# A change to a kernel

A Trainium2 kernel in raw Bass. Each change is traced through the code before it is run; then its result is given, and at the end why.

## The inputs

From the reference program:

~~~python
kernel_name = 'mk_adaln_d1_jaxref_r8_2e1a45'
~~~

The reference program's inputs, by name, type and shape:

~~~text
L0_attn_hidden_states: float32 [1, 1024, 512]
L0_attn_w_qkv: float32 [512, 6144]
L0_attn_w_o: float32 [4096, 512]
L0_ffn_gate_qweight: int32 [64, 1376]
L0_ffn_gate_scales: float16 [4, 1376]
L0_ffn_gate_zeros: int32 [4, 172]
L0_ffn_up_qweight: int32 [64, 1376]
L0_ffn_up_scales: float16 [4, 1376]
L0_ffn_up_zeros: int32 [4, 172]
L0_ffn_down_qweight: int32 [172, 512]
L0_ffn_down_scales: float16 [11, 512]
L0_ffn_down_zeros: int32 [11, 64]
L0_c: float32 [1, 512]
L0_wmod: float32 [512, 3072]
~~~

## The kernel

This version passes the check below. Parts that the changes do not touch are left out, as marked.

~~~python
import numpy as np
import concourse.bass as bass
from concourse import mybir
F32 = mybir.dt.float32
F32R = mybir.dt.float32r
F16 = mybir.dt.float16
I32 = mybir.dt.int32
ALU = mybir.AluOpType
ACT = mybir.ActivationFunctionType
P = 128
S = 1024
H = 512
NH, NKV, D = 32, 8, 128
G = NH // NKV
NT = S // P
KT = H // P
HALF = 512
INTER = 1376
PACK = 8
NC_FULL, C_LAST = INTER // P, INTER % P
NCH = NC_FULL + 1
ROWS = P // PACK
MASKED = 1.0e30
EPS = 1e-5
PAIRS = NKV // 2
UNITS = 2 * NT
BLOCKS = NT * (NT + 1)
A, B = 0, 1
GATE_BANK = 3
MOD_BANK = 6
T_BANK, O_BANK, M_BANK = 4, 6, 7
USES = ([("q", A, g) for g in range(G - 1)] + [("k", A, 0), ("v", A, 0), ("v", B, 0), ("q", A, G - 1)]
        + [("q", A, g) for g in range(G)] + [("q", B, g) for g in range(G)] + [("k", B, 0)]
        + [("q", B, g) for g in range(G)])
NU = len(USES)
RING = 4
LAG = 2
NORM_PARTS = [[slice(0, 4), slice(4, 8)], [slice(0, 8)]]
NORM_PARTS_BEFORE = [0, 2]
FINB = 4
XNB = 4
LNF = 4
PT = 3
USE_QA1, USE_QB0, USE_KB, USE_QB1 = 7, 11, 15, 16
HEAD_GROUPS = ([("q", A, g, 0) for g in range(G - 1)]
               + [("k", A, 0, 0), ("v", A, 0, 0), ("v", A, 1, 0), ("q", A, G - 1, 0), ("v", A, 2, 0), ("v", A, 3, 0),
                  ("k", A, 0, 1)] + [("v", A, t, 0) for t in range(4, NT)])
HEAD_USES = [USES.index((kind, A, 0 if kind == "v" else n)) for kind, _hd, n, _half in HEAD_GROUPS]
HEAD_BANKS = (4, 5, 6)
SCORES_AFTER = [5, 7, 8, 9]
FILL = {}
for _i in range(G):
    FILL[(A, _i)] = [(int(_i == 0), ("q", A, _i, 1), USE_QA1 + _i)]
    FILL[(A, G + _i)] = [(0, ("q", B, _i, 0), USE_QB0 + _i)]
    FILL[(B, _i)] = [(int(_i == 0), ("q", B, _i, 1), USE_QB1 + _i)]
FILL[(A, NT - 1)] += [(2, ("k", B, 0, 0), USE_KB), (4, ("k", B, 0, 1), USE_KB)]
WO_AFTER = [9, 10, 11, 12]
WO_SLOTS = {(B, 0, 2): [0, 1], (B, 1, 0): [2], (B, 1, 1): [3]}
GROUPS = HEAD_GROUPS + [f[1] for hd in range(2) for i in range(NT) for f in FILL.get((hd, i), [])]
NG = len(GROUPS)
LAST_GROUP = []
for _u, (_k, _hd, _g) in enumerate(USES):
    _of = [n for n, (k, hd, m, half) in enumerate(GROUPS)
           if k == _k and (k == "v" or hd == _hd) and (k != "q" or m == _g)]
    if _k == "q":
        _of = [_of[0 if _u < USE_QA1 or _u in range(USE_QB0, USE_KB) else 1]]
    LAST_GROUP.append(max(_of))
def group_index(kind, hd, n, half):
    return GROUPS.index((kind, hd, n, half))
def block_index(hd, i, s):
    return hd * (BLOCKS // 2) + i * (i + 1) // 2 + s
def score_slots(hd, i):
    if hd == A and i == NT - 1:
        return [5, 6, 7, 7]
    return {0: [0, 0, 0, 0], 1: [0, 0, 1, 2], 4: [0, 1, 3, 4], 5: [0, 1, 3, 4], 6: [0, 2, 3, 5]}.get(i, [0, 1, 2, 3])
def wo_slot(hd, i):
    return i + 1
def slots(i):
    return range(i + 1 + LAG)
def uses_of(unit):
    return sorted({f[2] for f in FILL.get(unit, [])}) if unit else []
def next_unit(hd, i):
    if i + 1 < NT:
        return hd, i + 1
    return (B, 0) if hd == A else None
def group_bank(n):
    return HEAD_BANKS[n % len(HEAD_BANKS)] if n < len(HEAD_GROUPS) else M_BANK
def product_bank(n):
    return M_BANK if n < UNITS - 1 else 0
def score_width(i):
    return (i + 1) * P if i < 4 else (i + 1) * P // 2
def build(nc, x_in, w_qkv, w_o, qw, sc, zr, c_in, w_mod, sqrt_dist, head_table, ident_in, shift_in, out):
    at = [((nc.sbuf_base if not callable(nc.sbuf_base) else nc.sbuf_base()) + 63) // 64 * 64]
    def place(name, shape, dtype, offset=None):
        size = int(np.prod(shape[1:])) * mybir.dt.size(dtype)
        where = at[0] if offset is None else offset
        if offset is None:
            at[0] += (size + 31) // 32 * 32
        return nc.alloc_sbuf_tensor_at(name, shape, dtype, offset=where)
    x = place("x", [P, NT, H], F32)
    h_hi = place("h_hi", [P, KT, S], F32R)
# ... lines 102 to 144 left out
    wmod = place("wmod", [P, 3, KT, H], F32)
# ... lines 146 to 149 left out
    silu_b = place("silu_b", [P, KT, P], F32)
# ... lines 151 to 153 left out
    wmod2 = place("wmod2", [P, 3, KT, H], F32, base)
# ... lines 155 to 159 left out
    ln_f2 = place("ln_f2", [P, LNF, HALF], F32, ln_f2_at)
    xn2 = place("xn2", [P, XNB, H], F32, ln_f2_at - XNB * H * 4)
# ... lines 162 to 191 left out
    ps = nc.alloc_psum_tensor("ps", [P, 8, 512], F32)
    def r32(ap):
        return ap.bitcast(F32)
    sem = lambda name: nc.alloc_semaphore(name)
# ... lines 196 to 199 left out
    mod_loaded = [sem(f"mod_loaded{m}") for m in range(6)]
# ... lines 201 to 216 left out
    ln_f_done = sem("ln_f_done")
# ... lines 218 to 228 left out
    proj_done = sem("proj_done")
    proj_hi = sem("proj_hi")
    proj_split = sem("proj_split")
    s_done = sem("s_done")
# ... lines 233 to 243 left out
    y_done = sem("y_done")
    x_added = sem("x_added")
# ... lines 246 to 265 left out
    def alone(eng):
        eng.sem_inc(waits_passed, 1)
    def o_parts(n):
        return (o_hi, o_lo) if n < UNITS - 1 else (last_o_hi, last_o_lo)
    def d_parts(c):
        return (d_hi[:, c % 2, :], d_lo[:, c % 2, :]) if c < NCH - 1 else (last_d_hi, last_d_lo)
    W3 = w_qkv.rearrange("(k p) n -> p k n", p=P)
    def use_columns(u, it):
        kind, hd, g = USES[u]
        if kind == "q":
            return it * (2 * G * D) + (hd * G + g) * D
        return it * (2 * D) + (NH * D + (NKV * D if kind == "v" else 0) + hd * D)
    def h_lo_done(n, k):
        if n == 0:
            return h_lo_dve, k + 1
        return (h_lo_pool, k // 2 + 1) if k % 2 else (h_lo_dve, 2 * KT + k // 2 + 1)
    LN_BANK = lambda half, f: half * KT + f
    block = nc.Block()
    with block:
        @block.sync
        def _(sp):
            for t in range(NT):
                sp.dma_start(x[:, t, :], x_in[t * P:(t + 1) * P, :]).then_inc(x_in_sem[t], 16)
            wm = w_mod.rearrange("(k p) (m n) -> p m k n", p=P, m=6)
            sp.dma_start(table[:, :, :, :, :], head_table).then_inc(consts_loaded, 16)
            sp.dma_start(sdist[:, :], sqrt_dist).then_inc(consts_loaded, 16)
            with sp.Fori(0, PAIRS) as it:
                def load_wo(hd):
                    sp.wait_ge(wo_ready, (it * 2 + hd) * G + 1)
                    alone(sp)
                    rows = bass.ds(it * (2 * G * D) + hd * G * D, G * D)
                    sp.dma_start(wo_raw[:, :, :], w_o[rows, :].rearrange("(g p) n -> p g n", p=P)
                                 ).then_inc(wo_loaded, 16)
                for u in range(NU):
                    slot = u % RING
                    sp.wait_ge(w_ready, it * NU + (u + 1))
                    alone(sp)
                    sp.dma_start(w_raw[:, slot, :, :], W3[:, :, bass.ds(use_columns(u, it), P)]
                                 ).then_inc(w_loaded[slot], 16)
                    if u == 2:
                        load_wo(A)
                    if u == USE_QA1 + G:
                        load_wo(B)
            sp.wait_ge(s_done, PAIRS * UNITS * G)
            for j, m in enumerate((4, 3, 5)):
                sp.dma_start(wmod2[:, j, :, :], wm[:, m, :, :]).then_inc(mod_loaded[m], 16)
            sp.wait_ge(proj_done, PAIRS * NG + 1)
            sp.wait_ge(wo_ready, PAIRS * 2 * G + 1)
            sp.dma_start(shifts[:, :], shift_in).then_inc(shifts_loaded, 16)
            def load_gu(c, par, width, count):
                sp.wait_ge(wf_ready, count)
                alone(sp)
                for m in range(2):
                    cols = bass.ds(c * P, width)
                    for k in range(KT):
                        src = qw[m][k * ROWS:(k + 1) * ROWS, cols]
                        sp.dma_start(q4[:, par, m, k, 0:width],
# ... lines 323 to 334 left out
            def load_down(c):
                par, rows = c % 2, (ROWS if c < NC_FULL else C_LAST // PACK)
                sp.dma_start(qd[0:rows * PACK, par, :],
                             qw[2][c * ROWS:c * ROWS + rows, :].unsqueeze(1).to_broadcast([rows, PACK, H])
                             ).then_inc(d_loaded[par], 16)
                sp.dma_start(sd[:, par, :], sc[2][c:c + 1, :].to_broadcast([P, H])
                             ).then_inc(d_loaded[par], 16)
                sp.dma_start(zd[:, par, :], zr[2][c:c + 1, :].to_broadcast([P, H // PACK])
                             ).then_inc(d_loaded[par], 16)
            sp.wait_ge(x_added, PAIRS * UNITS + 1)
            for c in range(NCH):
                if c >= 2:
# ... lines 347 to 354 left out
        def _(pool):
            pool.sem_inc(w_ready, RING)
            def layer_norm(n, ln_f, half):
                for k in range(half * KT + 1, (half + 1) * KT, 2):
                    tok, f = slice(k // KT * HALF, (k // KT + 1) * HALF), k % KT
                    pool.wait_ge(h_hi_done, n * 2 * KT + k + 1)
                    pool.tensor_tensor(h_lo[:, f, tok], ln_f[:, k % LNF, :], r32(h_hi[:, f, tok]),
                                       ALU.subtract).then_inc(h_lo_pool, 1)
            with pool.Fori(0, PAIRS) as it:
                def scale_wo(hd, g):
                    pool.wait_ge(wo_loaded, it * 32 + (hd + 1) * 16)
                    pool.tensor_tensor(wo_raw[:, g, :], wo_raw[:, g, :], gate_a[:, :], ALU.mult
                                       ).then_inc(wo_scaled, 1)
                def split_use(u):
                    slot = u % RING
                    pool.wait_ge(w_loaded[slot], it * (NU // RING * 16) + (u // RING + 1) * 16)
                    pool.wait_ge(proj_done, it * NG + (LAST_GROUP[u - RING] + 2 if u >= RING else 1))
                    alone(pool)
                    pool.tensor_scalar(w_hi[:, slot, :, :], w_raw[:, slot, :, :], 1.0, 1.0, ALU.mult, ALU.mult
                                       ).then_inc(w_hi_done, 1)
                    pool.wait_ge(w_hi_done, it * NU + (u + 1))
                    pool.tensor_tensor(w_lo[:, slot, :, :], w_raw[:, slot, :, :], r32(w_hi[:, slot, :, :]),
                                       ALU.subtract).then_inc(w_ready, 1)
                def normalise(hd, i, g):
                    pool.wait_ge(inv_ready, it * (UNITS * G) + ((hd * NT + i) * G + g + 1))
                    alone(pool)
                    rows = probs[:, i % 2, g, 0:(i + 1) * P]
                    pool.tensor_scalar(rows, rows, inv[:, i % 2, g:g + 1], 1.0, ALU.mult, ALU.mult
                                       ).then_inc(normed, 1)
# ... lines 384 to 402 left out
            def lo_weights(n, m, par, width):
                pool.wait_ge(wf_hi, n + 1)
                pool.tensor_tensor(gu_lo[:, par, m, :, 0:width],
                                   wf[:, m, 0:KT * width].rearrange("p (k n) -> p k n", k=KT),
                                   r32(gu_hi[:, par, m, :, 0:width]), ALU.subtract).then_inc(wf_split, 1)
            def lo_activation(n, c, half, width):
                pool.wait_ge(act_hi, n + 1)
                tok = slice(half * HALF, (half + 1) * HALF)
                pool.tensor_tensor(t_lo[0:width, c, tok], act2[0:width, half, :], r32(t_hi[0:width, c, tok]),
                                   ALU.subtract).then_inc(act_split, 1)
# ... lines 413 to 415 left out
            def ffn_chunk(c, par, width, following):
                if following:
                    for m in range(2):
                        lo_weights((c + 1) * 2 + m, m, 1 - par, following)
                else:
                    lo_down(0)
                for half in range(2):
                    lo_activation(c * 2 + half, c, half, width)
            def lo_down(c):
                n = P if c < NC_FULL else C_LAST
                pool.wait_ge(wf_hi, 2 * NCH + c + 1)
                hi, lo = d_parts(c)
                pool.tensor_tensor(lo[0:n, :], wf[0:n, c % 2, :], r32(hi[0:n, :]), ALU.subtract
                                   ).then_inc(wf_split, 1)
# ... lines 430 to 435 left out
        def _(act):
# ... lines 437 to 439 left out
            for j, m in enumerate((1, 0)):
                act.dma_start(wmod[:, j, :, :], wm[:, m, :, :]).then_inc(mod_loaded[m], 16)
            act.wait_ge(c_loaded, 16)
            nc.scalar.activation(c_tmp[:, 0, :], c_col[:, :], ACT.Exp, scale=-1.0).then_inc(silu_exp, 1)
            def move_row(n, rows):
                act.wait_ge(mod_row_done, n + 1)
                nc.scalar.activation(rows[0:1, n % 2, :], ps[0:1, 4 + n % 2, :], ACT.Copy).then_inc(mod_row_moved, 1)
            def square_root(part, tiles):
                act.wait_ge(var_ready, part + 1)
                nc.scalar.activation(std[:, tiles], moments[:, tiles, 1], ACT.Sqrt, bias=eps_col[:, 0:1]
                                     ).then_inc(std_ready, 1)
            def layer_norm(n, scale_col, bias_col, ln_f, between=(None, None)):
                for k in range(2 * KT):
                    half, f = k // KT, k % KT
                    if f == 0 and between[half]:
                        between[half]()
                    if k == 0:
                        act.wait_ge(cols_ready, n + 1)
                    act.wait_ge(xn_moved, n * NT + (half + 1) * (NT // 2))
                    if k >= LNF:
                        act.wait_ge(*h_lo_done(n, k - LNF))
                    nc.scalar.activation(ln_f[:, k % LNF, :], ps[:, LN_BANK(half, f), :], ACT.Identity,
                                         scale=mod_cols[:, scale_col, f:f + 1],
                                         bias=mod_cols[:, bias_col, f:f + 1]).then_inc(ln_f_done, 1)
            move_row(0, mod_rows)
            square_root(0, NORM_PARTS[0][0])
            act.wait_ge(x_in_sem[NT - 1], 16)
            act.dma_start(wmod[:, 2, :, :], wm[:, 2, :, :]).then_inc(mod_loaded[2], 16)
            move_row(1, mod_rows)
            square_root(1, NORM_PARTS[0][1])
            layer_norm(0, 0, 1, ln_f)
            with act.Fori(0, PAIRS) as it:
                def project_hi(kind, hd, n, half):
                    G_i = group_index(kind, hd, n, half)
                    act.wait_ge(proj_done, it * NG + (G_i + 2))
                    bank = ps[:, group_bank(G_i), :]
                    tok = slice(half * HALF, (half + 1) * HALF)
                    if kind == "q":
                        ins = nc.scalar.activation(q_hi[:, n, tok], bank, ACT.Copy,
                                                   scale=consts[:, 0, hd, n:n + 1])
                    elif kind == "k":
                        ins = nc.scalar.activation(k_hi[:, tok], bank, ACT.Copy)
                    else:
                        ins = nc.scalar.activation(v_hi[:, :, n, :],
                                                   bank[:, 0:2 * D].rearrange("p (a d) -> p a d", a=2), ACT.Copy)
                    ins.then_inc(proj_hi, 1)
                def exponential(hd, i, g):
                    n = (hd * NT + i) * G + g
                    act.wait_ge(shift_ready, it * (UNITS * G) + (n + 1))
                    rows = probs[:, i % 2, g, 0:(i + 1) * P]
                    nc.scalar.activation(rows, rows, ACT.Exp, scale=consts[:, 2, hd, g:g + 1],
                                         bias=shift[:, i % 2, g:g + 1],
                                         accum_out=rowsum[:, i % 2, g:g + 1]).then_inc(exp_done, 1)
                def split_wo_hi(hd, g):
                    act.wait_ge(y_done, it * UNITS + (hd * NT + 1))
                    act.wait_ge(wo_scaled, it * (2 * G) + (hd * G + g + 1))
                    nc.scalar.activation(wo_hi[:, g, :], wo_raw[:, g, :], ACT.Copy).then_inc(wo_hi_done, 1)
                act.wait_ge(head_consts, it + 1)
                for j, grp in enumerate(HEAD_GROUPS):
                    project_hi(*grp)
                    if j - 1 in SCORES_AFTER:
                        exponential(A, 0, SCORES_AFTER.index(j - 1))
                    if j in WO_AFTER:
                        split_wo_hi(A, WO_AFTER.index(j))
                for hd in range(2):
                    for i in range(NT):
                        nxt = next_unit(hd, i)
                        waiting = []
                        for s in slots(i):
                            if s <= i:
                                b = block_index(hd, i, s)
                                act.wait_ge(t_done, it * BLOCKS + (b + 2))
                                act.wait_ge(pv_done, it * BLOCKS + (b + 1))
                                nc.scalar.activation(pt_hi[:, b % PT, :], ps[:, T_BANK + b % 2, :], ACT.Copy
                                                     ).then_inc(pt_hi_done, 1)
                            for g in waiting:
                                exponential(*nxt, g)
                            waiting = [g for g in range(G) if nxt and score_slots(hd, i)[g] == s]
                            for slot, grp, _u in FILL.get((hd, i), []):
                                if slot == s:
                                    project_hi(*grp)
                            for g in WO_SLOTS.get((hd, i, s), []):
                                split_wo_hi(hd, g)
                        for g in waiting:
                            exponential(*nxt, g)
                        n = hd * NT + i
                        act.wait_ge(pv_done, it * BLOCKS + (block_index(hd, i, i) + 1 + PT))
                        if n < UNITS - 1:
                            act.wait_ge(y_done, it * UNITS + (n + 1))
                        nc.scalar.activation(o_parts(n)[0][:, :], ps[:, O_BANK, :], ACT.Copy
                                             ).then_inc(o_hi_done, 1)
            def hi_weights(n, m, par, width):
                act.wait_ge(wf_ready, n + 5)
                if n >= 4:
                    act.wait_ge(up_done, n // 2 * 2 - 2)
                nc.scalar.activation(gu_hi[:, par, m, :, 0:width],
                                     wf[:, m, 0:KT * width].rearrange("p (k n) -> p k n", k=KT), ACT.Copy
                                     ).then_inc(wf_hi, 1)
            def ffn_chunk(c, par, width, following):
                for half in range(2):
                    n = c * 2 + half
                    act.wait_ge(gate_done, n + 1)
                    if n >= 1:
                        act.wait_ge(silu_done, n)
                    nc.scalar.activation(sig[0:width, :], ps[0:width, 2 * (n % 4), :], ACT.Sigmoid
                                         ).then_inc(sig_done, 1)
                    if half == 0 and following:
                        for m in range(2):
                            hi_weights((c + 1) * 2 + m, m, 1 - par, following)
                    elif half == 0:
                        hi_down(0)
                    act.wait_ge(act_ready, n + 1)
                    nc.scalar.activation(t_hi[0:width, c, half * HALF:(half + 1) * HALF],
                                         act2[0:width, half, :], ACT.Copy).then_inc(act_hi, 1)
            def hi_down(c):
                n = P if c < NC_FULL else C_LAST
                act.wait_ge(wf_ready, 4 + 2 * NCH + c + 1)
                if 2 <= c < NCH - 1:
                    act.wait_ge(d_used, c - 1)
                nc.scalar.activation(d_parts(c)[0][0:n, :], wf[0:n, c % 2, :], ACT.Copy).then_inc(wf_hi, 1)
            move_row(2, mod_rows2)
            square_root(2, NORM_PARTS[1][0])
            move_row(3, mod_rows2)
            layer_norm(1, 2, 3, ln_f2, (lambda: hi_weights(0, 0, 0, P), lambda: hi_weights(1, 1, 0, P)))
            for c in range(NC_FULL):
                ffn_chunk(c, c % 2, P, P if c + 1 < NC_FULL else C_LAST)
            ffn_chunk(NC_FULL, 0, C_LAST, 0)
            for c in range(1, NCH):
                hi_down(c)
            for t in range(NT):
                act.wait_ge(y2_done, t + 1)
                if t >= 2:
                    act.wait_ge(fin_step, t - 1)
                nc.scalar.activation(o16[:, t % 2, :], ps[:, t, :], ACT.Copy).then_inc(o16_done, 1)
        @block.vector
        def _(dve):
# ... lines 576 to 579 left out
            dve.sem_inc(o_split, 1)
            dve.sem_inc(x_added, 1)
            dve.sem_inc(wf_ready, 4)
            dve.memset(eps_col[:, :], EPS).then_inc(silu_step, 1)
# ... lines 584 to 589 left out
            dve.wait_ge(silu_step, 4)
            dve.tensor_copy(silu_b[:, :, :], silu_c[:, :].unsqueeze(2).to_broadcast([P, KT, P])
                            ).then_inc(silu_ready, 1)
            def statistics(t):
                dve.bn_stats(stats[:, t, :], x[:, t, :]).then_inc(stat_step, 1)
            def aggregate(tiles, count):
                dve.wait_ge(stat_step, count)
                for t in range(tiles.start, tiles.stop):
                    dve.bn_aggr(moments[:, t, :], stats[:, t, :]).then_inc(stat_step, 1)
                count += tiles.stop - tiles.start
                dve.wait_ge(stat_step, count)
                dve.sem_inc(var_ready, 1)
                return count
            def clamp(gate, size, value, count):
                dve.scalar_tensor_tensor(out=size, in0=value, scalar=-1.0, in1=value, op0=ALU.mult, op1=ALU.max
                                         ).then_inc(gate_step, 1)
                dve.wait_ge(gate_step, count + 1)
                dve.tensor_scalar(size, size, 0.25, None, ALU.max).then_inc(gate_step, 1)
                dve.tensor_scalar(value, value, 0.0, 2.0, ALU.is_ge, ALU.mult).then_inc(gate_step, 1)
                dve.wait_ge(gate_step, count + 3)
                dve.scalar_tensor_tensor(out=gate, in0=value, scalar=-1.0, in1=size, op0=ALU.add,
                                         op1=ALU.mult).then_inc(gate_step, 1)
            def normalise_rows(n, half, xn):
                for t in range(half * 4, half * 4 + 4):
                    if t >= XNB:
                        dve.wait_ge(xn_moved, n * NT + t - XNB + 1)
                    dve.tensor_scalar(xn[:, t % XNB, :], x[:, t, :], moments[:, t, 0:1], rstd[:, t:t + 1],
                                      ALU.subtract, ALU.mult).then_inc(xn_ready, 1)
            def split_rows(n, half, ln_f):
                tok = slice(half * HALF, (half + 1) * HALF)
                for f in range(KT):
                    k = half * KT + f
                    dve.wait_ge(ln_f_done, n * 2 * KT + k + 1)
                    dve.tensor_copy(h_hi[:, f, tok], ln_f[:, k % LNF, :]).then_inc(h_hi_done, 1)
                    if n == 0 or k % 2 == 0:
                        dve.wait_ge(h_hi_done, n * 2 * KT + k + 1)
                        dve.tensor_tensor(h_lo[:, f, tok], ln_f[:, k % LNF, :], r32(h_hi[:, f, tok]),
                                          ALU.subtract).then_inc(h_lo_dve, 1)
            def inverse_std(tiles, part, count):
                dve.wait_ge(std_ready, part + 1)
                dve.reciprocal(rstd[:, tiles], std[:, tiles]).then_inc(stat_step, 1)
                dve.wait_ge(stat_step, count + 1)
                return count + 1
            count = 0
# ... lines 634 to 650 left out
            dve.wait_ge(mod_done, 2)
            dve.tensor_copy(g_tmp[:, 0, :], ps[:, GATE_BANK, :]).then_inc(gate_row, 1)
            dve.wait_ge(gate_row, 1)
            clamp(gate_a[:, :], g_tmp[:, 1, :], g_tmp[:, 0, :], 2)
# ... lines 655 to 657 left out
            with dve.Fori(0, PAIRS) as it:
                def project_lo(kind, hd, n, half):
                    G_i = group_index(kind, hd, n, half)
                    dve.wait_ge(proj_hi, it * NG + (G_i + 1))
                    bank = ps[:, group_bank(G_i), :]
                    tok = slice(half * HALF, (half + 1) * HALF)
                    if kind == "q":
                        ins = dve.scalar_tensor_tensor(out=q_lo[:, n, tok], in0=bank,
                                                       scalar=consts[:, 0, hd, n:n + 1],
                                                       in1=r32(q_hi[:, n, tok]), op0=ALU.mult, op1=ALU.subtract)
                    elif kind == "k":
                        ins = dve.tensor_tensor(k_lo[:, tok], bank, r32(k_hi[:, tok]), ALU.subtract)
                    else:
                        ins = dve.tensor_tensor(v_lo[:, :, n, :],
                                                bank[:, 0:2 * D].rearrange("p (a d) -> p a d", a=2),
                                                r32(v_hi[:, :, n, :]), ALU.subtract)
                    ins.then_inc(proj_split, 1)
                def bias_and_minimum(hd, i, g, blocks_before):
                    n = (hd * NT + i) * G + g
                    dve.wait_ge(s_done, it * (UNITS * G) + (n + 1))
                    dve.wait_ge(t_done, it * BLOCKS + (blocks_before + 1))
                    alone(dve)
                    w, wb = (i + 1) * P, score_width(i)
                    nb, bank = w // wb, 2 * (g % 2)
                    dve.tensor_tensor_reduce(
                        out=probs[:, i % 2, g, 0:w].rearrange("p (b n) -> p b n", b=nb),
                        in0=ps[:, bank:bank + nb, 0:wb],
                        in1=sdist[:, S - w:S].rearrange("p (b n) -> p b n", b=nb),
                        scale=1.0, scalar=3.0e38, op0=ALU.add, op1=ALU.min,
                        accum_out=low[:, i % 2, g:g + 1]).then_inc(s_biased, 1)
                    dve.wait_ge(s_biased, it * (UNITS * G) + (n + 3))
                    dve.tensor_tensor(shift[:, i % 2, g:g + 1], low[:, i % 2, g:g + 1],
                                      consts[:, 1, hd, g:g + 1], ALU.mult).then_inc(shift_ready, 1)
                def invert(hd, i, g):
                    dve.wait_ge(exp_done, it * (UNITS * G) + ((hd * NT + i) * G + g + 1))
                    dve.reciprocal(inv[:, i % 2, g:g + 1], rowsum[:, i % 2, g:g + 1]).then_inc(inv_ready, 1)
                def add_product(n):
                    i = n % NT
                    if n > NT:
                        dve.wait_ge(x_added, it * UNITS + (n + 1))
                        statistics(i - 1)
                    dve.wait_ge(y_done, it * UNITS + (n + 2))
                    dve.tensor_tensor(x[:, i, :], ps[:, product_bank(n), :], x[:, i, :], ALU.add
                                      ).then_inc(x_added, 1)
                dve.tensor_copy(consts[:, :, :, :], table[:, bass.ds(it, 1), :, :, :].rearrange(
                    "p a c h g -> p (a c) h g")).then_inc(head_consts, 1)
                dve.wait_ge(head_consts, it + 1)
                def split_wo_lo(hd, g):
                    dve.wait_ge(wo_hi_done, it * (2 * G) + (hd * G + g + 1))
                    dve.tensor_tensor(wo_lo[:, g, :], wo_raw[:, g, :], r32(wo_hi[:, g, :]), ALU.subtract
                                      ).then_inc(wo_ready, 1)
                for j, grp in enumerate(HEAD_GROUPS):
                    project_lo(*grp)
                    if j in WO_AFTER:
                        split_wo_lo(A, WO_AFTER.index(j))
                    if j in SCORES_AFTER:
                        bias_and_minimum(A, 0, SCORES_AFTER.index(j), 0)
                    if j - 2 in SCORES_AFTER:
                        invert(A, 0, SCORES_AFTER.index(j - 2))
                for hd in range(2):
                    for i in range(NT):
                        nxt = next_unit(hd, i)
                        waiting, exps = [], []
                        for s in slots(i):
                            if s <= i:
                                b = block_index(hd, i, s)
                                dve.wait_ge(pt_hi_done, it * BLOCKS + (b + 1))
                                dve.tensor_tensor(pt_lo[:, b % PT, :], ps[:, T_BANK + b % 2, :],
                                                  r32(pt_hi[:, b % PT, :]), ALU.subtract).then_inc(pt_split, 1)
                            if nxt:
                                fresh = [g for g in range(G) if score_slots(hd, i)[g] == s]
                                for g in fresh:
                                    bias_and_minimum(*nxt, g, block_index(hd, i, 0))
                                for g in waiting:
                                    invert(*nxt, g)
                                waiting = fresh
                            for slot, grp, _u in FILL.get((hd, i), []):
                                if slot == s:
                                    project_lo(*grp)
                            if s == wo_slot(hd, i) and 0 < hd * NT + i < UNITS - 1:
                                add_product(hd * NT + i - 1)
                            for g in WO_SLOTS.get((hd, i, s), []):
                                split_wo_lo(hd, g)
                        for g in waiting:
                            invert(*nxt, g)
                        n = hd * NT + i
                        dve.wait_ge(o_hi_done, it * UNITS + (n + 1))
                        hi, lo = o_parts(n)
                        dve.tensor_tensor(lo[:, :], ps[:, O_BANK, :], r32(hi[:, :]), ALU.subtract
                                          ).then_inc(o_split, 1)
                add_product(UNITS - 2)
                add_product(UNITS - 1)
            def dequantise(n, q, z, s, w, groups, rows, loaded, count, buffer_free):
                width = q.shape[-1]
                k = n_dq[0]
                n_dq[0] += 1
                dve.wait_ge(loaded, count)
                size = groups * width
                nv = nib[0:rows, 0:size].rearrange("p (k n) -> p k n", k=groups)
# ... lines 757 to 775 left out
                                         scalar=-1.0, in1=s, op0=ALU.add, op1=ALU.mult).then_inc(wf_ready, 1)
            n_dq = [0]
            def dequantise_gu(c, par, width, which=(0, 1)):
                for m in which:
                    n = 2 * c + m
                    dequantise(n, q4[:, par, m, :, 0:width], z4[:, par, m, :, 0:width // PACK],
                               s4[:, par, m, :, 0:width], wf[:, m, :], KT, P, gu_loaded[par],
                               (c // 2 + 1) * 16 * 2 * (KT + 2),
                               (lambda: dve.wait_ge(wf_split, n - 1)) if n >= 2 else None)
            dve.wait_ge(x_added, PAIRS * UNITS + 1)
            statistics(NT - 1)
            count = aggregate(slice(0, NT), count + PAIRS * (NT - 1) + 1)
            inverse_std(slice(0, NT), 2, count)
            normalise_rows(1, 0, xn2)
            dve.tensor_copy(silu_b2[:, :, :], silu_c[:, :].unsqueeze(2).to_broadcast([P, KT, P])
                            ).then_inc(silu_ready, 1)
            dve.wait_ge(shifts_loaded, 16)
            dequantise_gu(0, 0, P, (0,))
            dve.wait_ge(mod_done, 3)
            dve.tensor_scalar(mod_cols[:, 2, :], ps[:, MOD_BANK, 0:KT], 1.0, None, ALU.add).then_inc(gate_step, 1)
            dve.tensor_copy(mod_cols[:, 3, :], ps[:, MOD_BANK, KT:2 * KT]).then_inc(gate_step, 1)
            dve.wait_ge(gate_step, 8)
            dve.sem_inc(cols_ready, 1)
            dequantise_gu(0, 0, P, (1,))
            split_rows(1, 0, ln_f2)
            dve.wait_ge(mod_done, 4)
            dve.tensor_copy(gate_b[:, :], ps[:, M_BANK, :]).then_inc(gate_row, 1)
            normalise_rows(1, 1, xn2)
            split_rows(1, 1, ln_f2)
            def ffn_chunk(c, par, width, following):
                for half in range(2):
                    n = c * 2 + half
                    dve.wait_ge(sig_done, n + 1)
                    if n >= 1:
                        dve.wait_ge(act_ready, n)
                    dve.tensor_tensor(act1[0:width, :], ps[0:width, 2 * (n % 4), :], sig[0:width, :], ALU.mult
                                      ).then_inc(silu_done, 1)
                    dve.wait_ge(silu_done, n + 1)
                    dve.wait_ge(up_done, n + 1)
                    if n >= 2:
                        dve.wait_ge(act_split, n - 1)
                    dve.tensor_tensor(act2[0:width, half, :], ps[0:width, 2 * (n % 4) + 1, :],
                                      act1[0:width, :], ALU.mult).then_inc(act_ready, 1)
            def dequantise_down(c):
                n = P if c < NC_FULL else C_LAST
                dequantise(2 * NCH + c, qd[0:n, c % 2, :].unsqueeze(1), zd[0:n, c % 2, :].unsqueeze(1),
                           sd[0:n, c % 2, :].unsqueeze(1), wf[:, c % 2, :], 1, n, d_loaded[c % 2],
                           (c // 2 + 1) * 48, lambda: dve.wait_ge(wf_split, 2 * NCH + c - 1))
# ... lines 824 to 841 left out
        def _(pe):
# ... lines 843 to 846 left out
            def products(out_ap, terms, done=None):
                for n, (l_hi, l_lo, r_hi, r_lo) in enumerate(terms):
                    pe.matmul(out_ap, l_hi, r_hi, start=(n == 0), stop=False)
                    pe.matmul(out_ap, l_hi, r_lo, start=False, stop=False)
                    ins = pe.matmul(out_ap, l_lo, r_hi, start=False, stop=(n == len(terms) - 1))
                return ins
            def modulation_columns(w, which, rows, rows_before):
                for j, m in enumerate(which):
                    pe.wait_ge(mod_loaded[m], 16)
                    for k in range(KT):
                        ins = pe.matmul(ps[0:1, 4 + j, :], silu_c[:, k:k + 1], w[:, j, k, :],
# ... lines 858 to 864 left out
                ins.then_inc(mod_done, 1)
            def modulation_rows(w, m, bank, silu_b):
                pe.wait_ge(mod_loaded[m], 16)
                for k in range(KT):
                    ins = pe.matmul(ps[:, bank, :], silu_b[:, k, :], w[:, 2, k, :],
                                    start=(k == 0), stop=(k == KT - 1))
                ins.then_inc(mod_done, 1)
            def transpose_rows(n, half, xn):
                for t in range(half * 4, half * 4 + 4):
                    pe.wait_ge(xn_ready, n * NT + t + 1)
                    for f in range(KT):
                        c = (t % 4) * P
                        ins = pe.transpose(ps[:, LN_BANK(half, f), c:c + P], xn[:, t % XNB, f * P:(f + 1) * P],
                                           ident[:, :])
                    ins.then_inc(xn_moved, 1)
            def wait_h(n, half):
                for k in (half * KT + KT - 2, half * KT + KT - 1):
                    pe.wait_ge(*h_lo_done(n, k))
            pe.wait_ge(silu_ready, 1)
            pe.wait_ge(ident_loaded, 16)
            modulation_columns(wmod, (1, 0), mod_rows, 0)
            transpose_rows(0, 0, xn)
            pe.wait_ge(cols_ready, 1)
            transpose_rows(0, 1, xn)
            wait_h(0, 0)
            modulation_rows(wmod, 2, GATE_BANK, silu_b)
            with pe.Fori(0, PAIRS) as it:
                def project(kind, hd, n, half, use):
                    G_i = group_index(kind, hd, n, half)
                    in_head = G_i < len(HEAD_GROUPS)
                    if G_i < 3:
                        pe.wait_ge(ln_f_done, group_bank(G_i) + 1)
                    if in_head and G_i < 2:
                        pe.wait_ge(pt_split, it * BLOCKS + 2)
                    elif in_head and G_i < 3:
                        pe.wait_ge(o_split, it * UNITS + 1)
                    elif in_head:
                        pe.wait_ge(proj_split, it * NG + (G_i - 3 + 2))
                    else:
                        pe.wait_ge(proj_split, it * NG + (G_i + 1))
                    bank = ps[:, group_bank(G_i), :]
                    tok = slice(half * HALF, (half + 1) * HALF)
                    slot = use % RING
                    if kind == "v":
                        pe.wait_ge(w_ready, it * NU + (use + 2 + RING))
                        tt = slice(n * P, (n + 1) * P)
                        ins = products(bank[:, 0:2 * D],
                                       [(h_hi[:, k, tt], h_lo[:, k, tt], w_hi[:, slot:slot + 2, k, :],
                                         w_lo[:, slot:slot + 2, k, :]) for k in range(KT)])
                    else:
                        pe.wait_ge(w_ready, it * NU + (use + 1 + RING))
                        ins = products(bank, [(w_hi[:, slot, k, :], w_lo[:, slot, k, :], h_hi[:, k, tok],
                                               h_lo[:, k, tok]) for k in range(KT)])
                    ins.then_inc(proj_done, 1)
                def score(hd, i, g):
                    n = (hd * NT + i) * G + g
                    half = i // 4
                    need = max(group_index("q", hd, g, half), group_index("k", hd, 0, half))
                    pe.wait_ge(proj_split, it * NG + (need + 2))
                    pe.wait_ge(s_biased, it * (UNITS * G) + (n + 1))
                    lo = slice(i * P, (i + 1) * P)
                    wb = score_width(i)
                    for b in range((i + 1) * P // wb):
                        keys = slice(b * wb, b * wb + max(wb, 256))
                        ins = products(ps[:, 2 * (g % 2) + b, 0:max(wb, 256)],
                                       [(q_hi[:, g, lo], q_lo[:, g, lo], k_hi[:, keys], k_lo[:, keys])])
                    ins.then_inc(s_done, 1)
                def transpose_block(hd, i, s):
                    b = block_index(hd, i, s)
                    pe.wait_ge(pt_split, it * BLOCKS + (b + 1))
                    if b < 2:
                        pe.wait_ge(proj_split, it * NG + (len(HEAD_GROUPS) + b))
                    for g in range(G):
                        if s == 0:
                            pe.wait_ge(normed, it * (UNITS * G) + ((hd * NT + i) * G + g + 1))
                        ins = pe.transpose(ps[:, T_BANK + b % 2, g * P:(g + 1) * P],
                                           probs[:, i % 2, g, s * P:(s + 1) * P], ident[:, :])
                    ins.then_inc(t_done, 1)
                def attend(hd, i, s):
# ... lines 944 to 952 left out
                    ins.then_inc(pv_done, 1)
                    return ins
                def output_product(n, groups_before):
                    pe.wait_ge(o_split, it * UNITS + (n + 2))
                    pe.wait_ge(wo_ready, it * (2 * G) + ((n // NT + 1) * G + 1))
                    if n < UNITS - 1:
                        pe.wait_ge(x_added, it * UNITS + (n + 1))
                        pe.wait_ge(proj_split, it * NG + (groups_before + 1))
                    cols = [slice(g * P, (g + 1) * P) for g in range(G)]
                    hi, lo = o_parts(n)
                    products(ps[:, product_bank(n), :], [(hi[:, cols[g]], lo[:, cols[g]], wo_hi[:, g, :],
                                                          wo_lo[:, g, :]) for g in range(G)]).then_inc(y_done, 1)
                done = len(HEAD_GROUPS)
                for j, grp in enumerate(HEAD_GROUPS):
                    if grp == ("k", A, 0, 1):
                        wait_h(0, 1)
                    project(*grp, HEAD_USES[j])
                    if j in SCORES_AFTER:
                        score(A, 0, SCORES_AFTER.index(j))
                for hd in range(2):
                    for i in range(NT):
                        n = hd * NT + i
                        nxt = next_unit(hd, i)
                        for s in slots(i):
                            if s <= i:
                                transpose_block(hd, i, s)
                            if nxt:
                                for g in range(G):
                                    if score_slots(hd, i)[g] == s:
                                        score(*nxt, g)
                            for slot, grp, use in FILL.get((hd, i), []):
                                if slot == s:
                                    pe.wait_ge(x_added, it * UNITS + max(n, 1))
                                    project(*grp, use)
                                    done += 1
                            if s == wo_slot(hd, i) and 0 < n < UNITS - 1:
                                output_product(n - 1, done)
                            if s >= LAG:
                                attend(hd, i, s - LAG)
                output_product(UNITS - 2, done)
                output_product(UNITS - 1, done)
            pe.wait_ge(pt_split, PAIRS * BLOCKS + 2)
            pe.wait_ge(o_split, PAIRS * UNITS + 1)
            modulation_columns(wmod2, (4, 3), mod_rows2, 2)
            transpose_rows(1, 0, xn2)
            pe.wait_ge(silu_ready, 2)
            modulation_rows(wmod2, 5, M_BANK, silu_b2)
            pe.wait_ge(cols_ready, 2)
            pe.wait_ge(gate_row, 2)
            transpose_rows(1, 1, xn2)
            for c in range(NCH):
                width, par = (P if c < NC_FULL else C_LAST), c % 2
                for half in range(2):
                    n = 2 * c + half
                    tok = slice(half * HALF, (half + 1) * HALF)
                    if c == 0:
                        wait_h(1, half)
# ... lines 1010 to 1016 left out
            def down(c, t):
                rows = P if c < NC_FULL else C_LAST
                tok = slice(t * P, (t + 1) * P)
                l1, l2, (r1, r2) = t_hi[0:rows, c, tok], t_lo[0:rows, c, tok], (d[0:rows, :] for d in d_parts(c))
                pe.matmul(ps[:, t, :], l1, r1, start=(c == 0), stop=False)
                pe.matmul(ps[:, t, :], l1, r2, start=False, stop=False)
                return pe.matmul(ps[:, t, :], l2, r1, start=False, stop=(c == NCH - 1))
            pe.wait_ge(act_ready, 2 * NCH - 2)
            for c in range(NCH - 2):
# ... lines 1026 to 1036 left out
def kernel(**inputs):
# ... lines 1038 to 1043 left out
    def dram(name, a):
        a = _np.ascontiguousarray(a)
        arrays[name] = a
        return nc.dram_tensor(name, a.shape, _mybir.dt.from_np(a.dtype), kind="ExternalInput").ap()
# ... lines 1048 to 1058 left out
    args = [
# ... lines 1060 to 1071 left out
        nc.dram_tensor("out_dram", (S, H), F32, kind="ExternalOutput").ap(),
# ... lines 1073 to 1077 left out
~~~

## The check

Each version is built for the chip and then run in the instruction-level simulator with its race detector on. The run must end, and the outputs must be finite and agree with the reference within bounds. A version can fail by a data race, a semaphore race, a deadlock, NaN or inf, wrong values, a read of memory that it has not written, or a refusal by the build. The simulator fills memory that was never written with NaN and refuses most reads of bytes that still belong to an earlier tile. The race detector takes semaphore waits and drains, with what follows from them, as order. Queue order serves between TensorE's matmuls and transposes, except in the row-tile case below; on another engine it does not order a compute instruction's write after an earlier compute instruction's read, whatever the distance. It also counts as data races, when nothing orders them, two engines on one PSUM bank and 32-partition quadrant, reads included; two matmuls from different row tiles of one tiling mode into one bank and quadrant; and two Pool instructions in which different Q7 cores both read or both write the same 16 partitions, the cores being counted from each operand's start partition. A wait on an engine's compute instruction covers its earlier compute instructions. Most reads of SBUF or PSUM bytes last written under another tensor's name are refused, padding included.

## Change 1, to the kernel above

~~~diff
--- before.py
+++ after.py
@@ -26,7 +26,7 @@
 UNITS = 2 * NT
 BLOCKS = NT * (NT + 1)
 A, B = 0, 1
-GATE_BANK = 3
+GATE_BANK = 0
 MOD_BANK = 6
 T_BANK, O_BANK, M_BANK = 4, 6, 7
 USES = ([("q", A, g) for g in range(G - 1)] + [("k", A, 0), ("v", A, 0), ("v", B, 0), ("q", A, G - 1)]
@@ -48,14 +48,16 @@
 HEAD_USES = [USES.index((kind, A, 0 if kind == "v" else n)) for kind, _hd, n, _half in HEAD_GROUPS]
 HEAD_BANKS = (4, 5, 6)
 SCORES_AFTER = [5, 7, 8, 9]
+FIRST_SLOT = 2
+KB_SLOTS = (3, 5)
 FILL = {}
 for _i in range(G):
-    FILL[(A, _i)] = [(int(_i == 0), ("q", A, _i, 1), USE_QA1 + _i)]
+    FILL[(A, _i)] = [(FIRST_SLOT if _i == 0 else 0, ("q", A, _i, 1), USE_QA1 + _i)]
     FILL[(A, G + _i)] = [(0, ("q", B, _i, 0), USE_QB0 + _i)]
-    FILL[(B, _i)] = [(int(_i == 0), ("q", B, _i, 1), USE_QB1 + _i)]
-FILL[(A, NT - 1)] += [(2, ("k", B, 0, 0), USE_KB), (4, ("k", B, 0, 1), USE_KB)]
-WO_AFTER = [9, 10, 11, 12]
-WO_SLOTS = {(B, 0, 2): [0, 1], (B, 1, 0): [2], (B, 1, 1): [3]}
+    FILL[(B, _i)] = [(FIRST_SLOT if _i == 0 else 0, ("q", B, _i, 1), USE_QB1 + _i)]
+FILL[(A, NT - 1)] += [(KB_SLOTS[0], ("k", B, 0, 0), USE_KB), (KB_SLOTS[1], ("k", B, 0, 1), USE_KB)]
+WO_AFTER = {9: [0, 1], 10: [2], 11: [3]}
+WO_SLOTS = {(B, 0, 1): [0, 1], (B, 1, 0): [2, 3]}
 GROUPS = HEAD_GROUPS + [f[1] for hd in range(2) for i in range(NT) for f in FILL.get((hd, i), [])]
 NG = len(GROUPS)
 LAST_GROUP = []
@@ -72,9 +74,9 @@
 def score_slots(hd, i):
     if hd == A and i == NT - 1:
         return [5, 6, 7, 7]
-    return {0: [0, 0, 0, 0], 1: [0, 0, 1, 2], 4: [0, 1, 3, 4], 5: [0, 1, 3, 4], 6: [0, 2, 3, 5]}.get(i, [0, 1, 2, 3])
+    return {0: [0, 0, 1, 1], 1: [0, 0, 1, 2], 4: [0, 1, 3, 4], 5: [0, 1, 3, 4], 6: [0, 2, 3, 5]}.get(i, [0, 1, 2, 3])
 def wo_slot(hd, i):
-    return i + 1
+    return i + 1 if i > 0 else 0
 def slots(i):
     return range(i + 1 + LAG)
 def uses_of(unit):
@@ -307,7 +309,7 @@
                     if u == USE_QA1 + G:
                         load_wo(B)
             sp.wait_ge(s_done, PAIRS * UNITS * G)
-            for j, m in enumerate((4, 3, 5)):
+            for j, m in enumerate((4, 3)):
                 sp.dma_start(wmod2[:, j, :, :], wm[:, m, :, :]).then_inc(mod_loaded[m], 16)
             sp.wait_ge(proj_done, PAIRS * NG + 1)
             sp.wait_ge(wo_ready, PAIRS * 2 * G + 1)
@@ -499,8 +501,8 @@
                     project_hi(*grp)
                     if j - 1 in SCORES_AFTER:
                         exponential(A, 0, SCORES_AFTER.index(j - 1))
-                    if j in WO_AFTER:
-                        split_wo_hi(A, WO_AFTER.index(j))
+                    for g in WO_AFTER.get(j, []):
+                        split_wo_hi(A, g)
                 for hd in range(2):
                     for i in range(NT):
                         nxt = next_unit(hd, i)
@@ -515,11 +517,11 @@
                             for g in waiting:
                                 exponential(*nxt, g)
                             waiting = [g for g in range(G) if nxt and score_slots(hd, i)[g] == s]
+                            for g in WO_SLOTS.get((hd, i, s), []):
+                                split_wo_hi(hd, g)
                             for slot, grp, _u in FILL.get((hd, i), []):
                                 if slot == s:
                                     project_hi(*grp)
-                            for g in WO_SLOTS.get((hd, i, s), []):
-                                split_wo_hi(hd, g)
                         for g in waiting:
                             exponential(*nxt, g)
                         n = hd * NT + i
@@ -557,8 +559,10 @@
                 if 2 <= c < NCH - 1:
                     act.wait_ge(d_used, c - 1)
                 nc.scalar.activation(d_parts(c)[0][0:n, :], wf[0:n, c % 2, :], ACT.Copy).then_inc(wf_hi, 1)
+            act.wait_ge(s_done, PAIRS * UNITS * G)
+            act.dma_start(wmod2[:, 2, :, :], wm[:, 5, :, :]).then_inc(mod_loaded[5], 16)
+            square_root(2, NORM_PARTS[1][0])
             move_row(2, mod_rows2)
-            square_root(2, NORM_PARTS[1][0])
             move_row(3, mod_rows2)
             layer_norm(1, 2, 3, ln_f2, (lambda: hi_weights(0, 0, 0, P), lambda: hi_weights(1, 1, 0, P)))
             for c in range(NC_FULL):
@@ -708,8 +712,8 @@
                                       ).then_inc(wo_ready, 1)
                 for j, grp in enumerate(HEAD_GROUPS):
                     project_lo(*grp)
-                    if j in WO_AFTER:
-                        split_wo_lo(A, WO_AFTER.index(j))
+                    for g in WO_AFTER.get(j, []):
+                        split_wo_lo(A, g)
                     if j in SCORES_AFTER:
                         bias_and_minimum(A, 0, SCORES_AFTER.index(j), 0)
                     if j - 2 in SCORES_AFTER:
@@ -719,25 +723,31 @@
                         nxt = next_unit(hd, i)
                         waiting, exps = [], []
                         for s in slots(i):
+                            fresh = [g for g in range(G) if nxt and score_slots(hd, i)[g] == s]
+                            if i == 0:
+                                for g in fresh:
+                                    bias_and_minimum(*nxt, g, block_index(hd, i, 0))
                             if s <= i:
                                 b = block_index(hd, i, s)
                                 dve.wait_ge(pt_hi_done, it * BLOCKS + (b + 1))
                                 dve.tensor_tensor(pt_lo[:, b % PT, :], ps[:, T_BANK + b % 2, :],
                                                   r32(pt_hi[:, b % PT, :]), ALU.subtract).then_inc(pt_split, 1)
                             if nxt:
-                                fresh = [g for g in range(G) if score_slots(hd, i)[g] == s]
-                                for g in fresh:
-                                    bias_and_minimum(*nxt, g, block_index(hd, i, 0))
+                                if i > 0:
+                                    for g in fresh:
+                                        bias_and_minimum(*nxt, g, block_index(hd, i, 0))
                                 for g in waiting:
                                     invert(*nxt, g)
                                 waiting = fresh
+                            if i == 0 and s == wo_slot(hd, i) and hd == B:
+                                add_product(NT - 1)
+                            for g in WO_SLOTS.get((hd, i, s), []):
+                                split_wo_lo(hd, g)
                             for slot, grp, _u in FILL.get((hd, i), []):
                                 if slot == s:
                                     project_lo(*grp)
-                            if s == wo_slot(hd, i) and 0 < hd * NT + i < UNITS - 1:
+                            if i > 0 and s == wo_slot(hd, i) and hd * NT + i < UNITS - 1:
                                 add_product(hd * NT + i - 1)
-                            for g in WO_SLOTS.get((hd, i, s), []):
-                                split_wo_lo(hd, g)
                         for g in waiting:
                             invert(*nxt, g)
                         n = hd * NT + i
@@ -785,22 +795,22 @@
             dve.wait_ge(x_added, PAIRS * UNITS + 1)
             statistics(NT - 1)
             count = aggregate(slice(0, NT), count + PAIRS * (NT - 1) + 1)
-            inverse_std(slice(0, NT), 2, count)
-            normalise_rows(1, 0, xn2)
             dve.tensor_copy(silu_b2[:, :, :], silu_c[:, :].unsqueeze(2).to_broadcast([P, KT, P])
                             ).then_inc(silu_ready, 1)
             dve.wait_ge(shifts_loaded, 16)
             dequantise_gu(0, 0, P, (0,))
+            inverse_std(slice(0, NT), 2, count)
+            normalise_rows(1, 0, xn2)
             dve.wait_ge(mod_done, 3)
             dve.tensor_scalar(mod_cols[:, 2, :], ps[:, MOD_BANK, 0:KT], 1.0, None, ALU.add).then_inc(gate_step, 1)
             dve.tensor_copy(mod_cols[:, 3, :], ps[:, MOD_BANK, KT:2 * KT]).then_inc(gate_step, 1)
             dve.wait_ge(gate_step, 8)
             dve.sem_inc(cols_ready, 1)
             dequantise_gu(0, 0, P, (1,))
-            split_rows(1, 0, ln_f2)
+            normalise_rows(1, 1, xn2)
             dve.wait_ge(mod_done, 4)
             dve.tensor_copy(gate_b[:, :], ps[:, M_BANK, :]).then_inc(gate_row, 1)
-            normalise_rows(1, 1, xn2)
+            split_rows(1, 0, ln_f2)
             split_rows(1, 1, ln_f2)
             def ffn_chunk(c, par, width, following):
                 for half in range(2):
@@ -886,8 +896,9 @@
             transpose_rows(0, 0, xn)
             pe.wait_ge(cols_ready, 1)
             transpose_rows(0, 1, xn)
+            pe.wait_ge(ln_f_done, 1)
+            modulation_rows(wmod, 2, GATE_BANK, silu_b)
             wait_h(0, 0)
-            modulation_rows(wmod, 2, GATE_BANK, silu_b)
             with pe.Fori(0, PAIRS) as it:
                 def project(kind, hd, n, half, use):
                     G_i = group_index(kind, hd, n, half)
~~~

### Trace

1. Hunks, in order.
 - `GATE_BANK` goes from 3 to 0.
 - Fills of `(A,0)` and `(B,0)` move from slot 1 to slot 2. The k B groups at `(A,7)` move from slots 2, 4 to 3, 5. `WO_AFTER` and `WO_SLOTS` are regrouped.
 - `score_slots` for i=0 becomes [0,0,1,1]. `wo_slot` for i=0 goes from 1 to 0.
 - SP no longer loads `wmod2[:, 2]`.
 - ACT: wo_hi splits follow the new tables and stand before fills. It loads `wmod2[:, 2]` after `s_done`, and `square_root(2)` comes before `move_row(2)`.
 - DVE: for i=0 biases come before pt_lo, `add_product(7)` goes to slot 0 of `(B,0)`, and wo_lo splits precede fills.
 - DVE tail: inverse_std and normalise_rows come later, and `normalise_rows(1, 1)` precedes `split_rows(1, 0)`.
 - PE: the gate rows wait on `ln_f_done` 1 and precede `wait_h(0, 0)`.

2. Gate in bank 0. Its earlier user is `LN_BANK(0, 0)` = 0, read by ACT at k=0, which raises `ln_f_done` to 1. `pe.wait_ge(ln_f_done, 1)` closes that. DVE copies the bank to `g_tmp` after `mod_done` 2. Could the first score overwrite bank 0 during the copy? `score(A,0,0)` waits `proj_split` >= need+2 = 3+2 = 5, with one seeded. Four `project_lo` must be done, all issued on DVE after the copy, and a wait covers earlier instructions of that engine. Closed.

3. Can that wait lock up? ACT's k=0 needs `cols_ready` 1 and `xn_moved` 4. PE supplies the latter before, and has itself passed `cols_ready` 1. `wait_h(0, 0)` still precedes the projections. No cycle is visible.

4. Slots at `(A,7)`. In slot 5 PE runs `score(B,0,0)` before the project of k B half 1. Does the score need half 1? For i=0, `half = i // 4` = 0 and keys are 0..255, so half 0 from slot 3 is enough. `proj_split` >= need+2 is met by DVE at slot 3. The overwrite of `k_hi` follows `proj_done`, which covers the earlier A scores. Closed.

5. `(A,0)`, n=0. `slots(0)` is 0, 1, 2, so the fill at slot 2 exists. DVE waits in slot 0 for `s_done` of `(A,1,0)` and `(A,1,1)`, which PE issues after `transpose_block(A,0,0)`. ACT's pt_hi needs only `t_done` and `pv_done`. PE's scores g=2, 3 wait for the biases of g=0, 1. These advance. The fill waits `x_added` >= it*16+1, meaning every product of earlier trips has been added. Bank 7 is free.

6. `(B,0)`, n=8: bank 7, `M_BANK`. `product_bank(7)` = 7, and fill groups use `group_bank` = 7.
 - PE slot 0: transpose, scores `(B,1,0)` and `(B,1,1)`, then `output_product(7)` since `wo_slot` = 0. It waits `x_added` >= 8, `o_split` >= 9, `wo_ready` >= 5, all reachable; it raises `y_done` for product 7.
 - PE slot 1: scores g=2, 3.
 - PE slot 2: `project("q", B, 0, 1)` into bank 7, then attend.
 - DVE slot 0: biases g=0, 1, then pt_lo, then `add_product(7)`, which reads `ps[:, 7, :]` and takes `x_added` from 8 to 9.

7. Does anything hold the fill until that read is done? Its waits, at it=0:
 - `pe.wait_ge(x_added, it * UNITS + max(n, 1))` asks for 8. The seed is 1 and products 0 to 6 make 8. Product 7 would be 9, so the wait is already met.
 - `pe.wait_ge(proj_split, it * NG + (G_i + 1))` covers the previous group, k B half 1, split by DVE at slot 5 of `(A,7)`, before the add.
 - `w_ready` for use 16 asks for 21. `split_use(16)` itself waits only on its load, `proj_done` of an older group and Pool's own `w_hi_done`.

8. Do the waits between slots 0 and 2 cover it? `score(B,1,2)` has index 38 and waits `s_biased` >= 39. With two seeded (the DVE wait of n+3 shows this), that is bias index 36, `(B,1,0)`. `score(B,1,3)` waits for index 37, `(B,1,1)`. Both biases stand before `add_product(7)` on DVE because of the new i == 0 branch. They cannot cover a later read. The bias of g=2, which would, is not awaited before the fill.

9. Could Pool's `w_ready` carry the order indirectly? The Pool unit loop is left out. `uses_of(unit)` accepts None, which suits a call with the next unit; use 16 would then be split during `(A,7)`. The printed lines give no link to the add. Attend's lines are partly left out too, but attend comes after the fill at slot 2.

10. Previously the fill at slot 1 stood before `output_product(7)` in that slot, so 8 was the right count. Now product 7 sits in the bank when the fill starts. The fill's `start=True` matmul can overwrite bank 7 while DVE still reads it. Even without touching the same bytes at once, two engines on one bank and quadrant collide, as the Trainium skill's PSUM page states. For `(B,1)` and later i>0 fills at slot 0, the product comes at slot i+1, so n remains right.

11. Wo splits. ACT at `(B,0,1)` waits `y_done` >= it*16+9, product 7, before writing `wo_hi`; DVE has passed the same `y_done` in the add. Overwriting is safe. `wo_scaled` depends on Pool's unseen order, so no deadlock claim is made.

12. Tail. The ACT load repeats the `s_done` wait that SP had. `normalise_rows(1, 1)` needs `xn_moved` for half 0 only, and PE provides it before its `gate_row` 2 wait. Bank 7 is overwritten by transposes only after `gate_row` 2. `hi_weights` and LN progress with `cols_ready` 2. Nothing locks in the printed lines.

13. Weighing: the one definite fault is the unordered pair of `add_product(7)` reading bank 7 and PE's fill of `(B,0)` at slot 2 writing it, in the first trip. No earlier stop is visible. If Pool's hidden order happened to tie use 16 to the inverses of `(B,1)`, the gap would close, which looks unlikely. A data race is the forecast.

Verdict before the run: it fails with a data race (chance of passing: 8 in 100).

### Result

The version failed with a data race.

~~~text
PsumBankConflict: PSUM bank conflict (core 0): DVE READ(ps) and the earlier PE WRITE(ps) both use PSUM bank 7, partitions 0-31, and nothing orders them: the earlier instruction is PE instruction #872 and engine DVE is only synchronized with PE instructions through #854.
Prior Instruction I-5747 :  PE Matmult out=[dt.float32@ps_set+3584:[[4096, 128], [1, 512]]] in=[dt.float32r@h_hi_50_set+3584:[[4096, 128], [1, 512]], dt.float32r@w_lo_75_set+384:[[2048, 128], [1, 128]]] start_tensor_calc=False stop_tensor_calc=True tile_size=(128, 128) tile_position=(0, 0)  update:S[proj_done]++1
Current Instruction I-3166 : DVE TensorTensor wait:S[y_done]>=R[DVE_tmp_3163] out=[dt.float32@x_49_set+3584:[[4096, 128], [1, 512]]] in=[dt.float32@ps_set+3584:[[4096, 128], [1, 512]], dt.float32@x_49_set+3584:[[4096, 128], [1, 512]]] op=AluOpType.add  update:S[x_added]++1
~~~

## Trying a fix

Steps 7 to 10 found this: the `PE Matmult` of `("q", B, 0, 1)` and DVE's `add_product(7)` meet on PSUM bank 7. The fill waits for `x_added` 8 where 9 is needed, so DVE is synchronized only through PE #854, not #872.

~~~diff
--- before.py
+++ after.py
@@ -994,5 +994,5 @@
                             for slot, grp, use in FILL.get((hd, i), []):
                                 if slot == s:
-                                    pe.wait_ge(x_added, it * UNITS + max(n, 1))
+                                    pe.wait_ge(x_added, it * UNITS + (n + 1 if slot > wo_slot(hd, i) else max(n, 1)))
                                     project(*grp, use)
                                     done += 1
~~~

At `(B,0)` the fill now waits for 9, which only `add_product(7)` brings. That add needs the slot 0 product, the biases and pt_lo, none of which needs the fill. `(A,0)` still asks for 1, and every other fill precedes its unit's product and keeps its count. The remaining risk lies in what the early stop hid: the wo splits moved ahead against Pool's left-out order, and the reordered tail, whose buffers are partly unprinted. Chance of passing: 83 in 100.

The patched version passed the check.

The run confirms that a count of 9 at `(B,0)` closes the pair without a lock-up in the simulator; the patched version was not run on a chip. It cures the fault and adds no order elsewhere, since the other fills keep their counts. It holds the fill, and in PE's queue the attend behind it, until the add is done; the shared bank forbids the fill's overlap with the add. The try was wrong to derive #854 from the fill's count: that number comes from the add's own wait on `y_done`. It fits the last matmul of `output_product(7)`, since the six matmuls of the scores in slot 1 and the twelve of the fill lead from 854 to 872. The fix puts the fill after the read and leaves the add's wait as it was. The moved wo splits and the tail passed together with it; no run tested them alone.

## Why change 1 failed

The deciding rule is in the check: accesses of two engines to one PSUM bank and quadrant need an order between them. Here a wait that reaches the add's increment would have put the fill after the read. In the passing kernel the fill of `(B, 0)` preceded `output_product(7)` within slot 1, so a wait that reached product 6 was enough.

A chip could be harmed too: if the fill ran ahead of the read, x would get projection data instead of the product, and overlapping accesses collide per the PSUM page. In the simulated order the whole projection came before the read.

The trace in hindsight. The forecast was right, by the real cause. Steps 6 to 8 decided it and hold. Step 9 rested on the left-out Pool loop and step 13 called a hidden order unlikely; the message settles that nothing ordered the pair. Step 11 also left Pool's order open. The patched version has the same lines there, and its run ended, so it shows no deadlock in them. Attend's omitted lines did not matter, since it comes after the fill.

To carry over. When a change swaps two writes to one PSUM bank, check for each unit where their order flips that the later write is ordered after every read of the earlier one, by its own wait or through another. If nothing else gives that order, recount the wait.
